# A change to a kernel

A Trainium2 kernel in raw Bass. Each change is traced through the code before it is run; then its result is given, and at the end why.

## The inputs

From the reference program:

~~~python
kernel_name = 'mk_hybrid_d1_jaxref_r8_8e816c'
~~~

The reference program's inputs, by name, type and shape:

~~~text
L0_attn_a_x: float32 [16, 256, 128]
L0_attn_a_Wq: float32 [128, 128]
L0_attn_a_bq: float32 [128]
L0_attn_a_Wk: float32 [128, 128]
L0_attn_a_bk: float32 [128]
L0_attn_a_Wv: float32 [128, 128]
L0_attn_a_bv: float32 [128]
L0_attn_a_Wo: float32 [128, 128]
L0_attn_a_bo: float32 [128]
L0_attn_a_W1: float32 [128, 512]
L0_attn_a_b1: float32 [512]
L0_attn_a_W2: float32 [512, 128]
L0_attn_a_b2: float32 [128]
L0_attn_a_g1: float32 [128]
L0_attn_a_beta1: float32 [128]
L0_attn_a_g2: float32 [128]
L0_attn_a_beta2: float32 [128]
L0_attn_b_Wq: float32 [128, 1024]
L0_attn_b_bq: float32 [1024]
L0_attn_b_Wk: float32 [128, 1024]
L0_attn_b_bk: float32 [1024]
L0_attn_b_Wv: float32 [128, 1024]
L0_attn_b_bv: float32 [1024]
L0_attn_b_Wo: float32 [1024, 128]
L0_attn_b_bo: float32 [128]
L0_ffn_Wqkv: float32 [384, 128]
L0_ffn_bqkv: float32 [384]
L0_ffn_Wo: float32 [128, 128]
L0_ffn_bo: float32 [128]
L0_ffn_g1: float32 [128]
L0_ffn_be1: float32 [128]
L0_ffn_g2: float32 [128]
L0_ffn_be2: float32 [128]
L0_ffn_Wg: float32 [8, 128]
L0_ffn_W1: float32 [8, 128, 512]
L0_ffn_b1: float32 [8, 512]
L0_ffn_W2: float32 [8, 512, 128]
L0_ffn_b2: float32 [8, 128]
~~~

## The kernel

This version passes the check below. Parts that the changes do not touch are left out, as marked.

~~~python
from contextlib import ExitStack
import numpy as np
import concourse.bass as bass
from concourse import mybir
F32 = mybir.dt.float32
I32 = mybir.dt.int32
U32 = mybir.dt.uint32
ALU = mybir.AluOpType
ACT = mybir.ActivationFunctionType
AX = mybir.AxisListType
P = 128
D = 128
S, B = 16, 256
T = S * B
NT = T // P
PAIRS = NT // 2
# ... lines 17 to 50 left out
def after(eng, sem, count):
    if not (isinstance(count, int) and count <= 0):
        eng.wait_ge(sem, count)
def build(nc, A, out):
    ctx = ExitStack()
    with ctx:
# ... lines 57 to 60 left out
        bank = [ctx.enter_context(nc.psum_tensor(f"bank{b}", [P, 512], F32)) for b in range(4)]
# ... lines 62 to 111 left out
        def spin(pe, to, count):
            for _ in range(count):
                nc.tensor.matmul(to[:, 0:2 * P], ones[:, :], ones2, start=True, stop=True)
# ... lines 115 to 261 left out
        X_PARTS = ((0, 2), (2, 4), (4, 16), (16, 32))
        x_back = [sem(f"x_back{n}") for n in range(len(X_PARTS))]
# ... lines 264 to 291 left out
        def _(sp):
            xs = a["x"].rearrange("s (h p) d -> p (s h) d", p=P)
            for n, (lo, hi) in enumerate(X_PARTS):
                sp.dma_start(xa[:, lo:hi, :], xs[:, lo:hi, :]).then_inc(x_back[n], 16)
# ... lines 296 to 313 left out
        hat_kept = sem("hat_kept")
# ... lines 315 to 344 left out
        N_A = len(hats_a)
# ... lines 346 to 358 left out
        hats_b = [dict(width=4 * P, dst=wb_t[:, m, c:c + 4, :], cols=cols_b[:, m, c:c + 4],
                        parts=[(n * P, P, [(wb_raw[:, m, (c + n) * P:(c + n + 1) * P], centre[:, :])])
                               for n in range(4)]) for m in range(3) for c in (0, 4)]
        N_T = N_A + len(hats_f) + len(hats_b)
        for c in (0, 4):
            hats_b.append(dict(width=4 * P, dst=wk[:, c * P:(c + 4) * P], after=N_T,
                               turns=[(n * P, wb_t[:, 1, c + n, :], ident[:, :]) for n in range(4)]))
        for h0 in (0, 1, 8, 9):
            lo = DB * (h0 % 2)
            hats_b.append(dict(width=4 * P, dst=vo[:, h0:h0 + 7:2, :], scale=DB ** -0.5,
                               parts=[(n * P, P, [(wb_t[lo:lo + DB, 2, h0 // 2 + n, :], wb_o[lo:lo + DB, h0 // 2 + n, :])])
                                      for n in range(4)]))
        N_F = N_A + len(hats_f)
        N_HATS = N_F + len(hats_b)
        def hat_bank(n):
            if N_A <= n < N_A + HATS_FIRST:
                return bank[1 + n % 3]
            if N_A <= n < N_F:
                return bank[1 + n % 2]
            return bank[(HAT_BANK if n < N_A else HAT_BANK_B)[n % 2]]
        def hat_products(pe, jobs, first):
            for n, job in enumerate(jobs, first):
                to = hat_bank(n)
                back = 2 if N_A + 2 <= n < N_A + HATS_FIRST else 1
                after(pe, hat_kept, max(n - back, job.get("after", 0)))
                for at, lhsT, eye in job.get("turns", []):
                    last = nc.tensor.transpose(to[:, at:at + lhsT.shape[0]], lhsT, eye)
                for at, w, factors in job.get("parts", []):
                    for m, (lhsT, rhs) in enumerate(factors):
                        last = nc.tensor.matmul(to[:, at:at + w], lhsT, rhs, start=(m == 0), stop=(m == len(factors) - 1))
                last.then_inc(hat_done, 1)
        def with_bias(job):
            return "rows" in job or "cols" in job
        def hat_copies(eng, jobs, first, of_vector=False):
            for n, job in enumerate(jobs, first):
                if with_bias(job) != of_vector:
                    continue
                eng.wait_ge(hat_done, n + 1)
                after(eng, hat_kept, n)
                src = hat_bank(n)[:, 0:job["width"]]
                dst = job["dst"]
                def shaped(x):
                    return x.rearrange("p (n d) -> p n d", n=dst.shape[1]) if len(dst.shape) == 3 else x
                if "rows" in job:
                    copy = nc.vector.scalar_tensor_tensor(out=dst, in0=shaped(job["rows"]), scalar=ROW, in1=shaped(src),
                                                          op0=ALU.mult, op1=ALU.add)
                elif "cols" in job:
                    copy = nc.vector.tensor_tensor(dst, shaped(src), job["cols"].unsqueeze(2).to_broadcast([P, 4, P]),
                                                   ALU.add)
                else:
                    copy = nc.scalar.activation(dst, shaped(src), ACT.Copy, scale=job.get("scale", 1.0))
                copy.then_inc(hat_kept, 1)
        @on("tensor")
        def _(pe):
            pe.wait_ge(const_step, 2)
            spin(pe, bank[7], 5)
# ... lines 415 to 417 left out
            hat_products(pe, hats_a[:1], 0)
        @on("scalar")
        def _(act):
            hat_copies(act, hats_a[:1], 0)
# ... lines 422 to 433 left out
        TT, QM, KV, ND, WO, W2B = bank[0], bank[1], bank[2], bank[3], bank[6][:, 0:256], bank[7][:, 0:256]
# ... lines 435 to 449 left out
        def _(pe):
            g = a_s
            pe.wait_ge(hat_kept, 1)
            def body(i, s, has, lap):
# ... lines 454 to 459 left out
                if i == 5:
                    pe.wait_ge(folds_made, 1)
                    hat_products(pe, hats_a[1:], 1)
                if has(7):
                    p = i - 7
                    if p == 0:
                        pe.wait_ge(hat_kept, N_A)
# ... lines 467 to 478 left out
                if has(2):
                    p = i - 2
                    if i < 4:
                        spin(pe, bank[4], 1)
# ... lines 483 to 502 left out
                if has(0):
                    if i < 4:
                        spin(pe, bank[4], 3)
# ... lines 506 to 519 left out
                if has(4):
# ... lines 521 to 525 left out
                    for t in range(2):
                        cut = slice(t * P, (t + 1) * P)
                        last = nc.tensor.matmul(WO[:, cut], att_t[:, p % 3, cut], wa_o[:, :], start=True, stop=True)
# ... lines 529 to 546 left out
                if has(0):
                    if i < 4:
                        spin(pe, bank[4], 1)
# ... lines 550 to 555 left out
                if i == PAIRS + 7:
                    pe.wait_ge(w_o_in, 16 * len(loads_o))
                    hat_products(pe, hats_f[:3], N_A)
            pipeline(pe, PAIRS, 10, 1, body, PAIRS)
            hat_products(pe, hats_f[3:HATS_FIRST], N_A + 3)
        @on("scalar")
        def _(act):
            g = a_s
            def body(i, s, has, lap):
# ... lines 565 to 630 left out
                if i == 5:
                    hat_copies(act, hats_a[1:], 1)
                if i == PAIRS + 8:
                    hat_copies(act, hats_f[:3], N_A)
                if i == PAIRS + 9:
                    hat_copies(act, hats_f[3:6], N_A + 3)
# ... lines 637 to 641 left out
        def _(dve):
# ... lines 643 to 648 left out
            def body(i, s, has, lap):
# ... lines 650 to 678 left out
                if has(7):
# ... lines 680 to 683 left out
                    nc.vector.tensor_tensor(r1[:, p % 3, :, :], WO.rearrange("p (t d) -> p t d", t=2), xz[:, p % 4, :, :],
# ... lines 685 to 711 left out
                if has(0):
                    for n, (lo, hi) in enumerate(X_PARTS):
                        if lo <= 2 * i < hi:
                            dve.wait_ge(x_back[n], 16)
# ... lines 716 to 740 left out
                if i == PAIRS + 13:
                    dve.wait_ge(w_o_in, 16 * len(loads_o))
                    hat_copies(dve, hats_f[6:7], N_A + 6, of_vector=True)
# ... lines 744 to 815 left out
        def _(dve):
            hat_copies(dve, hats_f[7:HATS_FIRST], N_A + 7, of_vector=True)
# ... lines 818 to 833 left out
        def clear_p(dve, hats):
            dve.wait_ge(hat_kept, hats)
# ... lines 836 to 839 left out
        r_step, tabled = (sem("r_" + k) for k in ("step", "tabled"))
# ... lines 841 to 848 left out
        def early_list(dve, n, part):
# ... lines 850 to 855 left out
            elif part == 2:
# ... lines 857 to 862 left out
            elif part == 3:
                dve.wait_ge(r_step, made + 4)
                nc.vector.tensor_reduce(out=full_ends[:, :], in_=ends_1[:, :, :], axis=AX.X, op=ALU.add).then_inc(r_step, 1)
            elif part == 4:
# ... lines 867 to 869 left out
            elif part == 5:
# ... lines 871 to 873 left out
            elif part == 6:
# ... lines 875 to 877 left out
            elif part == 7:
                dve.wait_ge(r_step, made + 8)
                nc.vector.tensor_reduce(out=first_f[:, 0:EARLY], in_=rows_1[:, :, :], axis=AX.X, op=ALU.max).then_inc(r_step, 1)
            elif part == 8:
                dve.wait_ge(r_step, made + 9)
                nc.vector.tensor_copy(first_row[:, 0:EARLY], first_f[:, 0:EARLY]).then_inc(tabled, 1)
                nc.vector.tensor_reduce(out=owner_f[:, 0:EARLY], in_=passed_1[:, :, 1:], axis=AX.X, op=ALU.add).then_inc(r_step, 1)
            elif part == 9:
                dve.wait_ge(r_step, made + 10)
                nc.vector.tensor_copy(owner[:, 0:EARLY], owner_f[:, 0:EARLY]).then_inc(tabled, 1)
                nc.vector.memset(owner[:, ET:], 0)
                nc.vector.memset(drop[:, 0:DROP + EARLY], 0.0)
        def other_list(dve, n, part):
# ... lines 891 to 901 left out
            elif part == 1:
# ... lines 903 to 908 left out
            elif part == 2:
# ... lines 910 to 913 left out
            elif part == 3:
# ... lines 915 to 920 left out
            elif part == 4:
# ... lines 922 to 924 left out
            elif part == 5:
# ... lines 926 to 929 left out
            elif part == 6:
# ... lines 931 to 933 left out
            elif part == 7:
                dve.wait_ge(r_step, made + 13)
                nc.vector.tensor_copy(first_row[:, EARLY:], first_f[:, EARLY:]).then_inc(tabled, 1)
                nc.vector.tensor_copy(owner[:, EARLY:ET], owner_f[:, EARLY:]).then_inc(tabled, 1)
            elif part == 8:
                dve.wait_ge(tabled, n * 4 + 4)
# ... lines 940 to 942 left out
            elif part == 9:
# ... lines 944 to 956 left out
        VB = [bank[3], bank[4], bank[5]]
        AHEAD, ACT_RELU = 3, 9
        def turn_tile(pe, n, k):
            pe.wait_ge(loaded[k], times(k, ZS, n) + 16)
            nc.tensor.transpose(VB[k][:, 256:256 + P], zs(k)[:, 0:D], ident[:, :]).then_inc(e_s["turned"], 1)
# ... lines 962 to 974 left out
        def output_tile(pe, n, k):
# ... lines 976 to 979 left out
            for m in range(FC):
                nc.tensor.matmul(VB[k][:, 0:P], hid_e[:, k, m, :], we_t[:, k, F + m * P:F + (m + 1) * P],
                                 start=(m == 0), stop=False)
            nc.tensor.matmul(VB[k][:, 0:P], zt[:, k, 0, 0:P], we_t[:, k, 2 * F:], start=False, stop=True).then_inc(g["v"], 1)
# ... lines 984 to 987 left out
        def rows_turned(act, n, k):
            act.wait_ge(e_s["turned"], n * ET + k + 1)
            nc.scalar.activation(zt[:, k, 0, 0:P], VB[k][:, 256:256 + P], ACT.Copy, bias=HAT).then_inc(e_s["zt"], 1)
# ... lines 991 to 995 left out
        def second_matrix(dve, n, k):
            e = dve.value_load(owner[0:1, bass.ds(k, 1)], min_val=0, max_val=E - 1)
            nc.vector.tensor_copy(we_t[:, k, F:], we[:, bass.ds(e, 1), F:].rearrange("p a n -> p (a n)")).then_inc(e_s["w2"], 1)
        def attention_block(n, src_dram, stored_before):
            o, ob, os_, oa = n * PAIRS, n * M_BODIES, n * (MEANS_BY_DVE + 9), n * (2 * PAIRS - MEANS_BY_DVE)
            TT, QV, KB, SB, WO, AV, GB, RB = (bank[k] for k in range(8))
# ... lines 1002 to 1004 left out
            def _(sp):
# ... lines 1006 to 1009 left out
                for k, (lo, hi) in enumerate(G_PARTS):
                    sp.dma_start(xa[:, lo:hi, :], rows[:, lo:hi, :]).then_inc(x_back[k], 16)
# ... lines 1012 to 1020 left out
                            .then_inc(p_in[c], 16)
                pipeline(sp, PAIRS, 1, 1, body, PAIRS)
            @on("tensor")
            def _(pe):
                g = m_s
                def body(i, s, has, lap):
                    if has(1):
                        p = i - 1
                        if i == 1:
                            spin(pe, WO, 1)
                        pe.wait_ge(g["zt0"], o + p + 1)
                        after(pe, g["q"], o + p)
                        after(pe, g["v"], o + p)
                        nc.tensor.matmul(QV[:, 0:256], wf_qkv[:, 0:D], zt_m[:, p % 6, :], start=True, stop=True)
                        for t in range(2):
                            last = nc.tensor.matmul(QV[:, 256 + t * P:256 + (t + 1) * P], zt_m[:, p % 6, t * P:(t + 1) * P],
                                                    wf_qkv[:, 2 * D:], start=True, stop=True)
                        last.then_inc(g["qv"], 1)
                    if has(0):
                        pe.wait_ge(g["z0"], o + i + 1)
                        after(pe, g["zt0"], o + i)
                        after(pe, g["zt1"], o + i - 6)
                        for t in range(2):
                            last = nc.tensor.transpose(TT[:, t * P:(t + 1) * P], z1[:, i % 3, t, :], ident[:, :])
                        last.then_inc(g["turned0"], 1)
                    if has(8):
# ... lines 1047 to 1052 stand in the diff
                        if p == K_SEEN:
                            nc.tensor.matmul(RB[:, 2 * E:3 * E], ones[:, :], gone[:, c, 0, :], start=True, stop=True)
                        nc.tensor.matmul(RB[:, 0:2 * E], lower[:, :], hot[:, c, :, :].rearrange("p t e -> p (t e)"),
                                         start=True, stop=False)
                        nc.tensor.matmul(RB[:, 0:2 * E], ones[:, :], gone[:, c, :, :].rearrange("p t e -> p (t e)"),
                                         start=False, stop=True).then_inc(g["rank"], 1)
                    if has(7):
                        p = i - 7
                        if i == PAIRS + 6:
                            turn_tile(pe, n, 2)
                        pe.wait_ge(g["zt1"], o + p + 1)
                        after(pe, g["gate_read"], o + p)
                        for t in range(2):
                            last = nc.tensor.matmul(GB[:, t * E:(t + 1) * E], zg_t[:, p % 3, t * P:(t + 1) * P], wg[:, :],
                                                    start=True, stop=True)
                        last.then_inc(g["gate"], 1)
                    if n == 0 and i == PAIRS + 1:
                        pe.wait_ge(g["v"], o + PAIRS)
                    hat_products(pe, *hats_between(n, i))
                    if has(5):
                        p = i - 5
                        pe.wait_ge(g["att_t"], o + p + 1)
                        after(pe, g["wo_kept"], o + p)
                        for t in range(2):
                            cut = slice(t * P, (t + 1) * P)
                            nc.tensor.matmul(WO[:, cut], att_t[:, p % 3, cut], wf_o[:, :], start=True, stop=False)
                            last = nc.tensor.matmul(WO[:, cut], zt_m[:, p % 6, cut], rf0[:, :], start=False, stop=True)
                        last.then_inc(g["wo"], 1)
                    if has(1):
                        p, c = i - 1, (i - 1) % 3
                        pe.wait_ge(g["q"], o + p + 1)
                        pe.wait_ge(g["k"], o + p + 1)
                        pe.wait_ge(g["kd"], o + p + 1)
                        after(pe, g["own"], 2 * (o + p))
                        for t in range(2):
                            for q in range(4):
                                at = t * P + 32 * q
                                last = nc.tensor.matmul(SB[32 * q:32 * q + 32, t * P:(t + 1) * P], q_s[:, c, at:at + 32],
                                                        k_x[:, c, :, at:at + 32], start=True, stop=True)
                        last.then_inc(g["s"], 1)
                    if has(0):
                        pe.wait_ge(g["zt0"], o + i + 1)
                        after(pe, g["k"], o + i)
                        after(pe, g["kd"], o + i)
                        nc.tensor.matmul(KB[:, 0:256], wf_qkv[:, D:2 * D], zt_m[:, i % 6, :], start=True,
                                         stop=True).then_inc(g["kk"], 1)
                    if has(6):
# ... lines 1100 to 1110 stand in the diff
                        for t in range(2):
                            last = nc.tensor.transpose(TT[:, 256 + t * P:256 + (t + 1) * P], pay[:, p % PAYS, t, 0:D], ident[:, :])
                        last.then_inc(g["turned1"], 1)
                    if has(4):
                        p, c = i - 4, (i - 4) % 3
                        pe.wait_ge(p_in[c], uses(p, 3, 64))
                        pe.wait_ge(g["v"], o + p + 1)
                        after(pe, g["att_t"], o + p)
                        for t in range(2):
                            for h in range(HM):
                                last = nc.tensor.matmul(AV[DM * h:DM * (h + 1), t * P:(t + 1) * P],
                                                        v_m[:, p % 6, t, DM * h:DM * (h + 1)], p_t[:, c, :, t * HM + h, :],
                                                        start=True, stop=True)
                        last.then_inc(g["att"], 1)
# ... lines 1125 to 1131 stand in the diff
                    spin(pe, WO, 5)
                pipeline(pe, PAIRS, 9, 1, body, PAIRS)
                nc.tensor.matmul(GB[:, 0:E], ones[:, :], gone[:, LAST, 1, :], start=True, stop=False)
                nc.tensor.matmul(GB[:, 0:E], ones[:, :], hot[:, LAST, 1, :], start=False, stop=True).then_inc(totals, 1)
            @on("scalar")
            def _(act):
                g = m_s
                def body(i, s, has, lap):
                    if has(6):
                        p = i - 6
                        act.wait_ge(g["att"], o + p + 1)
                        after(act, g["wo"], o + p - 2)
                        nc.scalar.activation(att_t[:, p % 3, :], AV[:, 0:256], ACT.Copy).then_inc(g["att_t"], 1)
                    if has(3):
                        p = i - 3
                        act.wait_ge(g["centred"], o + p + 1)
                        nc.scalar.activation(s16[:, p % 3, :, :], s16[:, p % 3, :, :], ACT.Exp).then_inc(g["exp"], 1)
                    if has(2):
                        p, c = i - 2, (i - 2) % 3
                        act.wait_ge(g["qv"], o + p + 1)
                        after(act, g["s"], o + p - 2)
                        nc.scalar.activation(q_s[:, c, :], QV[:, 0:256], ACT.Copy, scale=DM ** -0.5).then_inc(g["q"], 1)
                    if has(1):
                        p = i - 1
                        act.wait_ge(g["turned0"], o + p + 1)
                        after(act, g["wo"], o + p - 5)
# ... lines 1158 to 1173 left out
                    if has(6):
                        p = i - 6
                        act.wait_ge(g["wo"], o + p + 1)
                        nc.scalar.activation(tmp[:, p % 3, :, :].rearrange("p t d -> p (t d)"), WO[:, 0:256],
# ... lines 1178 to 1190 left out
                    if has(1):
# ... lines 1192 to 1196 left out
                        for h in range(2):
                            rows_h = slice(DM * h, DM * (h + 1))
                            last = nc.scalar.activation(k_x[rows_h, c, h, :], KB[rows_h, 0:256], ACT.Copy)
                        last.then_inc(g["k"], 1)
                    hat_copies(act, *hats_between(n, i - 1))
                    if i == PAIRS + 5:
                        act.wait_ge(tabled, n * 4 + 2)
                        if n == 0:
                            act.wait_ge(hat_kept, N_F)
# ... lines 1206 to 1217 left out
                if n == 0:
                    act.wait_ge(hat_kept, N_A + 4)
                    nc.scalar.activation(p_t[:, :, :, :].rearrange("p a q g k -> p (a q g k)"),
                                         zero[:, 0:1].to_broadcast([P, 3 * P * 2 * HM]), ACT.Copy).then_inc(p_cleared, 1)
                pipeline(act, PAIRS, 8, 1, body, PAIRS)
            @on("vector")
            def _(dve):
                g = m_s
                def body(i, s, has, lap):
                    scores = SB[:, 0:2 * HM * 32].rearrange("p (g two k) -> p g two k", two=2, k=16)
                    logits = GB[:, 0:2 * E].rearrange("p (t e) -> p t e", t=2)
                    weight = rank_w[:, :].unsqueeze(1).to_broadcast([P, 2, E])
                    if has(13):
                        p = i - 13
                        dve.wait_ge(g["best"], 2 * (o + p) + 2)
                        nc.vector.tensor_tensor(hot[:, p % 3, :, :], weight, best[:, :].unsqueeze(2).to_broadcast([P, 2, E]),
                                                ALU.is_equal).then_inc(g["gone0"], 1)
                    if has(8):
                        c = (i - 8) % 3
                        dve.wait_ge(g["sum"], 3 * (o + i - 8) + 2)
                        nc.vector.tensor_tensor(inv2[:, c, :, :], inv[:, c, :].unsqueeze(2).to_broadcast([P, 2 * HM, 2]),
                                                pmask[:, :].unsqueeze(1).to_broadcast([P, 2 * HM, 2]),
                                                ALU.mult).then_inc(g["sum"], 1)
                    if has(13):
                        p, c = i - 13, (i - 13) % 3
                        dve.wait_ge(g["gone0"], o + p + 1)
                        nc.vector.tensor_tensor(gone[:, c, 1, :], gone[:, c, 0, :], hot[:, c, 0, :],
                                                ALU.add).then_inc(g["hot"], 1)
# ... lines 1246 to 1251 stand in the diff
                        bn([tmp[:, p % 3, 0, :], tmp[:, p % 3, 1, :]], p % 3, 2, g["stats1"])
                    if has(7):
                        p = i - 7
                        dve.wait_ge(g["s"], o + p + 1)
                        nc.vector.tensor_scalar_mul(s16[:, p % 3, :, :], scores[:, :, 0, :], pmask[:, 0:1]).then_inc(g["own"], 1)
                    if has(8):
                        p, c = i - 8, (i - 8) % 3
                        dve.wait_ge(g["sum"], 3 * (o + p) + 3)
                        nc.vector.tensor_tensor(p_x[:, c, :, :, :],
                                                s16[:, c, :, :].unsqueeze(2).to_broadcast([P, 2 * HM, 2, 16]),
                                                inv2[:, c, :, :].unsqueeze(3).to_broadcast([P, 2 * HM, 2, 16]),
                                                ALU.mult).then_inc(g["prob"], 1)
                    if has(7):
                        p, c = i - 7, (i - 7) % 3
                        dve.wait_ge(g["own"], 2 * (o + p) + 1)
                        nc.vector.scalar_tensor_tensor(out=s16[:, c, :, :], in0=scores[:, :, 1, :], scalar=pmask[:, 1:2],
                                                       in1=s16[:, c, :, :], op0=ALU.mult, op1=ALU.add).then_inc(g["own"], 1)
                    if has(11):
                        p, c = i - 11, (i - 11) % 3
                        dve.wait_ge(g["stats1"], o + p + 1)
                        after(dve, g["step"], os_ + min(p + 7, MEANS_BY_DVE + 9))
                        if p >= MEANS_BY_DVE:
                            after(dve, g["rstd"], ob + p + 7)
                            after(dve, g["shift"], ob + p + 7)
                        for k in (2, 3):
# ... lines 1277 to 1296 left out
                    if has(6):
# ... lines 1298 to 1302 left out
                        nc.vector.tensor_tensor(k_x[2 * DM:, c, 2:4, :], KB[2 * DM:, 0:256].unsqueeze(1).to_broadcast([2 * DM, 2, 256]),
                                                k_mask[2 * DM:, :].unsqueeze(2).to_broadcast([2 * DM, 2, 256]),
                                                ALU.mult).then_inc(g["kd"], 1)
                    if has(13):
# ... lines 1307 to 1310 left out
                        elif p == K_SEEN + 2:
# ... lines 1312 to 1332 left out
                    elif i == 14 + K_SEEN:
                        early_list(dve, n, 5)
                        early_list(dve, n, 6)
                    elif i == 15 + K_SEEN:
# ... lines 1337 to 1351 left out
                    if has(1):
                        p, c = i - 1, (i - 1) % 3
                        dve.wait_ge(g["stats0"], o + p + 1)
                        after(dve, g["step"], os_ + p - 2)
                        for k in (0, 1):
                            last = nc.vector.bn_aggr(mvs[:, c, k, :], stats[:, c, k, :])
                        last.then_inc(g["agg0"], 1)
                    if has(12):
                        p = i - 12
                        dve.wait_ge(g["seen"], o + p + 1)
                        nc.vector.tensor_reduce(out=best[:, :], in_=seen[:, :, :], axis=AX.X, op=ALU.max).then_inc(g["best"], 1)
                    if has(11):
                        p = i - 11
                        nc.vector.tensor_copy(pay[:, p % PAYS, :, 2 * D:].rearrange("p t a -> p (t a)").bitcast(U32),
                                              token[:, p * 2:(p + 1) * 2])
                        if p >= PAY_X_BY_DVE:
                            nc.vector.tensor_tensor(pay[:, p % PAYS, :, D:2 * D], both(xa, p),
                                                    b2f[:, :].unsqueeze(1).to_broadcast([P, 2, D]), ALU.add).then_inc(g["pay_x"], 1)
                    if has(7):
                        p, c = i - 7, (i - 7) % 3
                        dve.wait_ge(g["sum"], 3 * (o + p) + 1)
                        nc.vector.reciprocal(inv[:, c, :], sums[:, c, :]).then_inc(g["sum"], 1)
                    if has(0):
                        for k, (lo, _) in enumerate(G_PARTS):
                            if 2 * i == lo:
                                dve.wait_ge(x_back[k], 16 * (2 * n + 2))
# ... lines 1378 to 1391 stand in the diff
                    dve.wait_ge(tokens_made, 1)
                nc.vector.memset(hot[:, 2, 1, :], 0.0).then_inc(cleared, 1)
                nc.vector.tensor_copy(gone[:, 2, 1, :], rooms_row[:, :]).then_inc(cleared, 1)
                dve.wait_ge(cleared, 2 * n + 2)
                pipeline(dve, PAIRS, 14, 1, body, PAIRS)
            @on("gpsimd")
            def _(pool):
                g = m_s
                def body(i, s, has, lap):
                    if has(0) or has(9):
                        w, c = slice(0 if has(0) else 2, 4 if has(9) else 2), i % 3
                        if has(0):
                            pool.wait_ge(g["agg0"], oa + i + 1)
                            after(pool, g["z0"], o + i - 2)
                        if has(9):
                            pool.wait_ge(g["agg1"], o + i - 8)
                            after(pool, g["z1"], o + i - 11)
                        if i - 9 < MEANS_BY_DVE:
                            nc.gpsimd.tensor_tensor(var_m[:, c, w], mvs[:, c, w, 1], eps4[:, w], ALU.add)
                            nc.gpsimd.tensor_tensor(nmean[:, c, w], mvs[:, c, w, 0], minus4[:, w], ALU.mult).then_inc(g["step"], 1)
                            pool.wait_ge(g["step"], os_ + i + 1)
                        nc.gpsimd.tensor_tensor(rstd[:, c, w], var_m[:, c, w], half_neg[:, w], ALU.pow).then_inc(g["rstd"], 1)
                        pool.wait_ge(g["rstd"], ob + i + 1)
                        nc.gpsimd.tensor_tensor(shift[:, c, w], nmean[:, c, w], rstd[:, c, w], ALU.mult).then_inc(g["shift"], 1)
                    if has(8) and i - 8 < PAY_X_BY_DVE:
                        p = i - 8
# ... lines 1418 to 1432 left out
        def experts(n, target):
# ... lines 1434 to 1440 left out
            def _(pool):
                g = e_s
                def body(i, s, has, lap):
                    if has(4) and not isinstance(i, int):
# ... lines 1445 to 1450 left out
                    if has(4):
                        c = (s - 4) % 3
                        if isinstance(i, int):
# ... lines 1454 to 1460 left out
            def _(sp):
                g = e_s
                sp.wait_ge(tabled, n * 4 + 1)
# ... lines 1464 to 1466 left out
                def body(i, s, has, lap):
                    if isinstance(i, int) and i in ZS_OVER_PAY:
                        sp.wait_ge(sorted_[ZS_OVER_PAY[i] % PAYS], scattered(ZS_OVER_PAY[i]))
                    if isinstance(i, int) and i < ZS:
# ... lines 1471 to 1474 left out
                    if isinstance(i, int) and i == EARLY:
                        sp.wait_ge(tabled, n * 4 + 3)
# ... lines 1477 to 1482 left out
            def _(pe):
                g = e_s
                def body(i, s, has, lap):
                    c, c1, c2 = s % 3, (s - 1) % 3, (s - 2) % 3
                    if isinstance(i, int) and i < AHEAD:
# ... lines 1488 to 1506 left out
                    if has(2):
# ... lines 1508 to 1511 left out
                        for m in range(FC):
                            nc.tensor.matmul(VB[c2][:, 0:P], hid_e[:, c2, m, :], we_t[:, c2, F + m * P:F + (m + 1) * P],
                                             start=(m == 0), stop=False)
                        nc.tensor.matmul(VB[c2][:, 0:P], zt[:, c2, 0, 0:P], we_t[:, c2, 2 * F:], start=False,
# ... lines 1516 to 1518 left out
            def _(act):
                g = e_s
                def body(i, s, has, lap):
                    c, c1 = s % 3, (s - 1) % 3
                    if isinstance(i, int) and i < AHEAD:
# ... lines 1524 to 1531 left out
                    if isinstance(i, int) and AHEAD <= i <= ACT_RELU:
                        relu_half(act, n, i - 1, "b")
                    if has(0):
                        after(act, g["hid_b"], o + i - 1)
                        if isinstance(i, int) and i + 1 == EARLY:
                            act.wait_ge(tabled, n * 4 + 4)
# ... lines 1538 to 1540 left out
            def _(dve):
                g = e_s
                def body(i, s, has, lap):
                    c, c1 = s % 3, (s - 1) % 3
                    if isinstance(i, int) and i < AHEAD:
                        return
                    if isinstance(i, int) and i == EARLY:
                        dve.wait_ge(tabled, n * 4 + 4)
                    if has(0):
                        e = dve.value_load(owner[0:1, bass.ds(i, 1)], min_val=0, max_val=E - 1)
                    if has(3):
                        dve.wait_ge(g["v"], o + i - 2)
                        nc.vector.bn_stats(stats[:, c, 0, :], VB[c][:, 0:P]).then_inc(g["stats"], 1)
                        dve.wait_ge(g["stats"], o + i - 2)
                    if has(1) and not (isinstance(i, int) and i <= ACT_RELU):
                        dve.wait_ge(g["hid_b"], o + i)
                        nc.vector.tensor_scalar_max(hid_e[:, c1, 2:4, :], HB_[:, 0:256].rearrange("p (m t) -> p m t", m=2),
                                                    0.0).then_inc(g["relu_b"], 1)
                    if has(3):
                        nc.vector.bn_aggr(mv[:, c, :], stats[:, c, 0, :]).then_inc(g["agg"], 1)
                    if has(4):
                        nc.vector.scalar_tensor_tensor(out=tmp[:, c1, 0, :], in0=VB[c1][:, 0:P], scalar=mv[:, c1, 0:1],
                                                       in1=g2f[:, :], op0=ALU.subtract, op1=ALU.mult).then_inc(g["tmp"], 1)
                    if has(3):
                        dve.wait_ge(g["agg"], o + i - 2)
                        nc.vector.tensor_scalar_add(var_e[:, c, :], mv[:, c, 1:2], EPS).then_inc(g["var"], 1)
                    if has(4):
                        dve.wait_ge(g["tmp"], o + i - 3)
                        if has(7):
                            dve.wait_ge(stored[(s - 7) % 3], lap(7, 3) * 16 + (times((s - 7) % 3, 3, n) + 16))
                        row = zs((s - 4) % ZS)
                        nc.vector.tensor_tensor(dest[:, c1, :], row[:, 2 * D:].bitcast(U32), drop[:, bass.ds(i, 1)], ALU.add).then_inc(g["dest"], 1)
                        dve.wait_ge(g["rstd"], o + i - 3)
                        nc.vector.scalar_tensor_tensor(out=xout[:, c1, 0, :], in0=tmp[:, c1, 0, :],
                                                       scalar=rstd[:, c1, 0:1], in1=row[:, D:2 * D], op0=ALU.mult,
                                                       op1=ALU.add).then_inc(g["y"], 1)
                    if has(0):
                        after(dve, g["v"], o + i - 2)
# ... lines 1579 to 1587 stand in the diff
                "stats0", "agg", "step", "rstd", "shift", "z", "turned", "zt", "gram", "gram_kept", "xw", "xw_kept", "fac", "fac_kept",
                "bo", "m", "m_kept",
                "out", "x3")}
            b_stored = a_stored
            def stored_to(k, count):
                return count + 16 * len(range(k, PAIRS, 3))
            DEPTH, FIRST = 4, 7
            TB, MB, OB = bank[0], bank[1], bank[2]
            XW, FAC = wide[:, 0:1024], wide[:, 1024:2048]
            G_COLS = slice(256, 384)
            @on("sync")
            def _(sp):
                for k in range(3):
                    sp.wait_ge(stored[k], times(k, 3, 1))
                rows = x2_dram[:, :].rearrange("(t p) d -> p t d", p=P)
                for k, (lo, hi) in enumerate(G_PARTS):
                    sp.dma_start(xa[:, lo:hi, :], rows[:, lo:hi, :]).then_inc(x_back[k], 16)
                x3_rows = x3_dram[:, :].rearrange("(h p s) d -> p h s d", p=P, s=S)
                def body(i, s, has, lap):
                    if has(3):
                        sp.wait_ge(b_s["x3"], i - 2)
                        sp.dma_start(x3_rows[:, :, bass.ds(i - 3, 1), :].rearrange("p h a d -> p h (a d)"),
                                     xout[:, s % 3, :, :]).then_inc(b_stored[s % 3], 16)
                pipeline(sp, PAIRS, DEPTH, 3, body, FIRST)
            @on("gpsimd")
            def _(pool):
# ... lines 1614 to 1617 left out
                    after(pool, g["z"], i - 2)
                    nc.gpsimd.tensor_tensor(var_m[:, c, 0:2], mvs[:, c, 0:2, 1], eps4[:, 0:2], ALU.add)
                    nc.gpsimd.tensor_tensor(nmean[:, c, 0:2], mvs[:, c, 0:2, 0], minus4[:, 0:2], ALU.mult).then_inc(g["step"], 1)
                    pool.wait_ge(g["step"], i * 2 + 1)
                    nc.gpsimd.tensor_tensor(rstd[:, c, 0:2], var_m[:, c, 0:2], half_neg[:, 0:2], ALU.pow).then_inc(g["rstd"], 1)
                    pool.wait_ge(g["rstd"], i + 1)
                    nc.gpsimd.tensor_tensor(shift[:, c, 0:2], nmean[:, c, 0:2], rstd[:, c, 0:2], ALU.mult).then_inc(g["step"], 1)
                    pool.wait_ge(g["step"], i * 2 + 2)
                    nc.gpsimd.tensor_tensor(shift[:, c, 0:2], shift[:, c, 0:2], hats[:, 0, 0:2], ALU.add).then_inc(g["shift"], 1)
                pipeline(pool, PAIRS, 1, 3, body, FIRST)
                clear_k(pool, hat_kept, N_HATS)
            @on("tensor")
            def _(pe):
                g = b_s
                def body(i, s, has, lap):
                    c, c1, c2 = ((s - k) % 3 for k in (0, 1, 2))
                    if has(2):
                        pe.wait_ge(g["gram_kept"], i - 1)
                        after(pe, g["xw_kept"], i - 2)
                        for k in range(2):
                            last = nc.tensor.matmul(XW[:, 512 * k:512 * (k + 1)], gram[:, c2, :], wk[:, 512 * k:512 * (k + 1)],
                                                    start=True, stop=True)
                        last.then_inc(g["xw"], 1)
                    if has(1):
                        pe.wait_ge(g["z"], i)
                        after(pe, g["gram_kept"], i - 1)
# ... lines 1644 to 1649 stand in the diff
                        for k in range(HB // 2):
                            last = nc.tensor.matmul(MB[:, 0:P], wb_t[:, 0, k, :], fac[:, c, k, :], start=(k == 0),
                                                    stop=(k == HB // 2 - 1))
                        last.then_inc(g["m"], 1)
                    if has(1):
                        pe.wait_ge(g["zt"], i)
                        for t in range(2):
# ... lines 1657 to 1664 stand in the diff
                            last = nc.tensor.matmul(FAC[lo:lo + DB, (h // 2) * D:(h // 2 + 1) * D],
                                                    xw[:, c2, h * DB:(h + 1) * DB], vo[:, h, :], start=True, stop=True)
                        last.then_inc(g["fac"], 1)
                    if has(3):
                        pe.wait_ge(g["m_kept"], i - 2)
                        after(pe, g["x3"], i - 3)
                        for t in range(2):
                            last = nc.tensor.matmul(OB[:, t * P:(t + 1) * P], zt[:, c, 0, t * P:(t + 1) * P],
                                                    m_sb[:, c, :], start=True, stop=True)
                        last.then_inc(g["out"], 1)
                pipeline(pe, PAIRS, DEPTH, 3, body, FIRST)
            @on("scalar")
            def _(act):
                g = b_s
                def body(i, s, has, lap):
                    c1, c2, c3 = ((s - k) % 3 for k in (1, 2, 3))
                    if has(2):
                        act.wait_ge(g["xw"], i - 1)
                        nc.scalar.activation(xw[:, c2, :], XW, ACT.Copy).then_inc(g["xw_kept"], 1)
# ... lines 1684 to 1697 stand in the diff
                g = b_s
                def body(i, s, has, lap):
                    c, c1, c2 = ((s - k) % 3 for k in (0, 1, 2))
                    if has(0):
                        if isinstance(i, int):
                            for k, (lo, _) in enumerate(G_PARTS):
                                if 2 * i == lo or (i == FIRST - 1 and lo > 2 * i):
                                    dve.wait_ge(x_back[k], 48)
                        bn([tile(xa, i * 2), tile(xa, i * 2 + 1)], c, 0, g["stats0"])
                        dve.wait_ge(g["stats0"], i + 1)
                        after(dve, g["step"], i * 2 - 4)
                    if has(3):
                        dve.wait_ge(g["m"], i - 2)
                        nc.vector.tensor_tensor(m_sb[:, c, :], MB[:, 0:P], bo[:, :], ALU.add).then_inc(g["m_kept"], 1)
                    if has(0):
                        for t in range(2):
                            last = nc.vector.bn_aggr(mvs[:, c, t, :], stats[:, c, t, :])
                        last.then_inc(g["agg"], 1)
                    if has(2):
                        dve.wait_ge(g["fac"], i - 1)
                        nc.vector.tensor_copy(fac[:, c2, :, :].rearrange("p c d -> p (c d)"), FAC).then_inc(g["fac_kept"], 1)
                    if has(3):
                        dve.wait_ge(g["out"], i - 2)
                        after(dve, b_stored[c], stored_to(c, lap(3) * 16))
                        nc.vector.tensor_tensor(xout[:, c, :, :], OB[:, 0:256].rearrange("p (t d) -> p t d", t=2),
                                                both(xa, i - 3), ALU.add).then_inc(g["x3"], 1)
                dve.wait_ge(w_o_in, 16 * len(loads_o))
                nc.vector.tensor_scalar_mul(bo[:, :], bo[:, :], ROW).then_inc(g["bo"], 1)
                dve.wait_ge(g["bo"], 1)
                pipeline(dve, PAIRS, DEPTH, 3, body, FIRST)
                clear_p(dve, N_HATS)
            return [(b_stored[k], stored_to(k, 16 * len(range(k, PAIRS, 3)))) for k in range(3)]
        a_done = [(s_, 16 * len(range(k, PAIRS, 3))) for k, s_ in enumerate(a_stored)]
        attention_block(0, x1_dram, a_done)
        @on("sync")
        def _(sp):
            sp.wait_ge(m_s["s"], PAIRS)
            for m, w in enumerate(("Wq", "Wk", "Wv")):
                sp.dma_start(wb_raw[:, m, :], b[w]).then_inc(wb_in, 16)
        experts(0, x2_dram[:, :])
        @on("tensor")
        def _(pe):
# ... lines 1740 to 1749 stand in the diff
        x3_done = block_b()
        attention_block(1, x3_dram, x3_done)
        experts(1, out[:, :, :].rearrange("s b d -> (s b) d"))
        @on("sync")
        def _(sp):
            for k in range(3):
                sp.wait_ge(stored[k], times(k, 3, 2))
        block = ctx.enter_context(nc.Block())
        @block.sync
        def _(eng):
            for stage in programs["sync"]:
                stage(eng)
        @block.gpsimd
        def _(eng):
            for stage in programs["gpsimd"]:
                stage(eng)
        @block.scalar
        def _(eng):
            for stage in programs["scalar"]:
                stage(eng)
        @block.vector
        def _(eng):
            for stage in programs["vector"]:
                stage(eng)
        @block.tensor
        def _(eng):
# ... lines 1776 to 1789 left out
~~~

## The check

Each version is built for the chip and then run in the instruction-level simulator with its race detector on. The run must end, and the outputs must be finite and agree with the reference within bounds. A version can fail by a data race, a semaphore race, a deadlock, NaN or inf, wrong values, a read of memory that it has not written, or a refusal by the build. The simulator fills memory that was never written with NaN and refuses most reads of bytes that still belong to an earlier tile.

## Change 1, to the kernel above

~~~diff
--- before.py
+++ after.py
@@ -1047,6 +1047,7 @@
                         p, c = i - 8, (i - 8) % 3
                         if i == PAIRS + 7:
                             hidden_tile(pe, n, 1)
+                            spin(pe, VB[1], 1)
                             output_tile(pe, n, 0)
                         pe.wait_ge(g["hot"], o + p + 1)
                         after(pe, g["placed"], o + p)
@@ -1100,11 +1101,12 @@
                         p = i - 6
                         if i == PAIRS + 5:
                             pe.wait_ge(g["wo_kept"], o + PAIRS)
+                            spin(pe, SB, 1)
                             turn_tile(pe, n, 0)
                             turn_tile(pe, n, 1)
                             hidden_tile(pe, n, 0)
-                        elif i > PAIRS and n:
-                            spin(pe, KB, 2)
+                        elif i > PAIRS and (n or i == PAIRS + 4):
+                            spin(pe, SB, 3 if i == PAIRS + 4 else 2)
                         pe.wait_ge(g["z1"], o + p + 1)
                         pe.wait_ge(g["zt0"], o + min(i + 1, PAIRS))
                         after(pe, g["zt1"], o + p)
@@ -1125,7 +1127,9 @@
                 if n == 0:
                     pe.wait_ge(hat_kept, N_A + HATS_FIRST)
                     pe.wait_ge(a_s["r2"], PAIRS)
-                    spin(pe, WO, 4)
+                    spin(pe, WO, 8)
+                    pe.wait_ge(x_back[0], 16 * (2 * n + 2))
+                    spin(pe, WO, 5)
                 else:
                     spin(pe, WO, 10)
                     pe.wait_ge(x_back[0], 16 * (2 * n + 2))
@@ -1246,6 +1250,14 @@
                     if n == 0 and i == PAIRS + 7:
                         dve.wait_ge(w_o_in, 16 * (len(loads_o) + 1))
                     hat_copies(dve, *hats_between(n, i - 6), of_vector=True)
+                    if i == PAIRS + 11:
+                        dve.wait_ge(tabled, n * 4 + 2)
+                        if n == 0:
+                            dve.wait_ge(hat_kept, N_F)
+                        second_matrix(dve, n, 0)
+                        second_matrix(dve, n, 1)
+                    if i == PAIRS + 12:
+                        second_matrix(dve, n, 2)
                     if has(11):
                         p = i - 11
                         dve.wait_ge(g["wo_kept"], o + p + 1)
@@ -1378,14 +1390,6 @@
                             elif 2 * i < lo < 2 * i + 2:
                                 dve.wait_ge(x_back[k], 16 * (2 * n + 2))
                         bn([tile(xa, i * 2), tile(xa, i * 2 + 1)], i % 3, 0, g["stats0"])
-                    if i == PAIRS + 11:
-                        dve.wait_ge(tabled, n * 4 + 2)
-                        if n == 0:
-                            dve.wait_ge(hat_kept, N_F)
-                        second_matrix(dve, n, 0)
-                        second_matrix(dve, n, 1)
-                    if i == PAIRS + 12:
-                        second_matrix(dve, n, 2)
                 if n > 0:
                     dve.wait_ge(totals, n)
                 else:
@@ -1579,9 +1583,12 @@
                         nc.vector.tensor_copy(we_t[:, c, F:], we[:, bass.ds(e, 1), F:].rearrange("p a n -> p (a n)"))\
                             .then_inc(g["w2"], 1)
                     if isinstance(i, int):
-                        if i < AHEAD + 5:
-                            other_list(dve, n, 2 * (i - AHEAD))
-                            other_list(dve, n, 2 * (i - AHEAD) + 1)
+                        if i == AHEAD:
+                            other_list(dve, n, 0)
+                            other_list(dve, n, 1)
+                            other_list(dve, n, 2)
+                        elif i < AHEAD + 8:
+                            other_list(dve, n, i - AHEAD + 2)
                 pipeline(dve, ET, 5, ZS, body, FIRST)
         def block_b():
             b_s = {k: sem("b_" + k) for k in (
@@ -1644,6 +1651,10 @@
                         for t in range(2):
                             last = nc.tensor.transpose(TB[:, t * P:(t + 1) * P], z1[:, c1, t, :], ident[:, :])
                         last.then_inc(g["turned"], 1)
+                    if isinstance(i, int) and i == 1:
+                        hat_products(pe, hats_b[9:10], N_F + 9)
+                    if isinstance(i, int) and i == 2:
+                        hat_products(pe, hats_b[11:12], N_F + 11)
                     if has(3):
                         pe.wait_ge(g["fac_kept"], i - 2)
                         after(pe, g["m_kept"], i - 3)
@@ -1657,8 +1668,12 @@
                             last = nc.tensor.matmul(TB[:, G_COLS], z1[:, c1, t, :], z1[:, c1, t, :], start=(t == 0),
                                                     stop=(t == 1))
                         last.then_inc(g["gram"], 1)
+                    if isinstance(i, int) and i == 1:
+                        hat_products(pe, hats_b[10:11], N_F + 10)
                     if has(2):
                         pe.wait_ge(g["xw_kept"], i - 1)
+                        if isinstance(i, int) and i == 2:
+                            pe.wait_ge(hat_kept, N_HATS)
                         after(pe, g["fac_kept"], i - 2)
                         for h in range(HB):
                             lo = DB * (h % 2)
@@ -1684,14 +1699,22 @@
                     if has(1):
                         act.wait_ge(g["turned"], i)
                         nc.scalar.activation(zt[:, c1, 0, :], TB[:, 0:256], ACT.Copy).then_inc(g["zt"], 1)
+                        if isinstance(i, int) and i == 1:
+                            hat_copies(act, hats_b[9:10], N_F + 9)
+                        if isinstance(i, int) and i == 2:
+                            hat_copies(act, hats_b[11:12], N_F + 11)
                         act.wait_ge(g["gram"], i)
                         nc.scalar.activation(gram[:, c1, :], TB[:, G_COLS], ACT.Copy).then_inc(g["gram_kept"], 1)
+                        if isinstance(i, int) and i == 1:
+                            hat_copies(act, hats_b[10:11], N_F + 10)
                     if has(0):
                         act.wait_ge(g["shift"], i + 1)
                         for t in range(2):
                             last = nc.scalar.activation(z1[:, s % 3, t, :], tile(xa, i * 2 + t), ACT.Identity,
                                                         bias=shift[:, s % 3, t:t + 1], scale=rstd[:, s % 3, t:t + 1])
                         last.then_inc(g["z"], 1)
+                    if isinstance(i, int) and i == 0:
+                        hat_copies(act, hats_b[8:9], N_F + 8)
                 pipeline(act, PAIRS, DEPTH - 1, 3, body, FIRST)
             @on("vector")
             def _(dve):
@@ -1740,10 +1763,10 @@
             pe.wait_ge(wb_in, 16 * 3)
             hat_products(pe, hats_b[:2], N_F)
             spin(pe, bank[0], 4)
-            hat_products(pe, hats_b[2:], N_F + 2)
+            hat_products(pe, hats_b[2:9], N_F + 2)
         @on("scalar")
         def _(act):
-            hat_copies(act, hats_b, N_F)
+            hat_copies(act, hats_b[:8], N_F)
         @on("vector")
         def _(dve):
             hat_copies(dve, hats_b, N_F, of_vector=True)
~~~

### Trace

1. Hunks in order.
 - PE has(8): `spin(pe, VB[1], 1)` at i = PAIRS+7, bank[4].
 - PE has(6): `spin(pe, SB, 1)` at PAIRS+5. The filler spins move from KB (bank[2]) to SB (bank[3]), three at PAIRS+4 and also for n = 0.
 - PE start, n = 0: spins of WO (bank[4]) around a wait on `x_back[0]`.
 - DVE attention: the `second_matrix` group moves earlier in the same body (`tabled`, `hat_kept`, `we_t`).
 - DVE experts: `other_list` parts are spread over more trips.
 - block_b PE: jobs 9, 10, 11 of `hats_b` enter trips 1 and 2, with a wait `hat_kept >= N_HATS` before FAC.
 - block_b ACT: copies 8 to 11 enter trips 0 to 2.
 - The stage before block_b is cut to products `[2:9]` and ACT copies `[:8]`.

2. `spin(pe, VB[1], 1)` writes bank[4] columns 0:256. Could ACT still be reading there? `rows_turned` reads `VB[k][:, 256:256 + P]` and then increments `e_s["zt"]`. `hidden_tile(pe, n, 1)` stands just before; its lines are left out, though it needs zt of tile 1. The WO readers ended with `pe.wait_ge(g["wo_kept"], o + PAIRS)` at PAIRS+5. No fault is visible.

3. `spin(pe, SB, 1)` at PAIRS+5 follows that same wait. `wo_kept` of pair 15 depends on wo, att_t, att and p_in, hence on prob, which DVE makes after both `own` reads of SB for pair 15. The wait on `wo_kept` closes this one.

4. The filler: `elif i > PAIRS and (n or i == PAIRS + 4): spin(pe, SB, 3 if i == PAIRS + 4 else 2)`. PAIRS = 16. For n = 0 it runs only at i = 20. By then has(5) has waited for `att_t` of pair 15 (p = i-5), which follows prob 15 and both own reads. Safe for n = 0.

5. For n = 1 it runs at i = 17, 18, 19, 20. Is SB free at i = 17? The last scores are written in has(1), p = i-1 = 15, at i = 16: `nc.tensor.matmul(SB[...` with `last.then_inc(g["s"], 1)`. SB is a single buffer with columns 0:256 in use, exactly what the spin overwrites. Its readers are DVE has(7), p = i-7: pair 15 is read at DVE trip 22 by `tensor_scalar_mul(s16..., scores[:, :, 0, :], ...)` and by the `scalar_tensor_tensor` over `scores[:, :, 1, :]`, each incrementing `own`. The only PE wait on `own` is `after(pe, g["own"], 2 * (o + p))` in has(1), which does not execute at i = 17 because p would be 16.

6. Do other PE waits before the spin at i = 17 cover DVE trip 22's reads?
 - has(8), p = 9: `pe.wait_ge(g["hot"], o + p + 1)`. DVE raises `hot` for pair 9 in has(13) at trip 22. That is the same trip, but the `hot` instruction stands above both has(7) reads, with the bn of `tmp` and others between. So trip 21 is known finished, and own(15) is not.
 - has(7), p = 10: zt1 of pair 10, whose statistics come from DVE has(11) at trip 21. Its `gate_read` count o+10 concerns gates of pair 9, which feed `best` at trip 21. Neither reaches own(15).
 - has(5), p = 12: `att_t` of pair 12 comes from ACT trip 18. Program order on ACT puts exp of pair 14 (trip 17) before it, so own(14) is covered. exp of pair 15 stands after att_t in ACT trip 18, so own(15) is not.
 - has(1) and has(0) do not run. The `z1` and `zt0` waits stand after the spin.
 The scores of pair 15 can therefore be overwritten by ones products before or while DVE reads them.

7. Was the old KB target covered? KB's readers are ACT `k` and DVE `kd`, and has(1) of pair 15 at i = 16 waited for `k` and `kd` at o+16. KB was ordered; SB carries exactly the result made from it and has no such wait. The Trainium skill's PSUM page says a matmul write and a VectorE read of one bank × quadrant at once raise PSUM_COLLISION, so even disjoint columns would not help; here the same bytes are hit.

8. Opening spins for n = 0: after `a_s["r2"] >= PAIRS` WO was already spun four times. The wait `x_back[0] >= 32` matches the second load on that semaphore, and sync issues it without needing this PE stage. Harmless.

9. `second_matrix` at trip 27 now stands before the body's `early_list` calls. If the part incrementing `tabled` to n*4+2 were issued in trip 27, DVE would block itself. K_SEEN and those lines are left out, so this stays undecided.

10. `other_list`: i = 3 gives parts 0, 1, 2; i = 4 gives 3; i = 8 gives 7; i = 10 gives 9. Part 7 raises `tabled` toward n*4+4, which DVE awaits at i = EARLY, so EARLY must exceed 8, and the experts' FIRST must exceed 10. Both values are left out.

11. block_b hats. Job 9 waits `hat_kept` N_F+8 (copies through 7), which ACT and DVE made earlier. Copy 8 on ACT trip 0 follows z 1, and product 8 precedes block_b. Job 10 needs copy 8. Copy 10 follows gram 1, and z 2 follows copy 10. At trip 2 job 11 needs copy 9; copy 11 stands after zt 2, which PE needs for gram 2. Then PE waits N_F+12 = N_HATS, met by copy 11. There is no cycle. `vo` is read only after that wait, and `wk` is covered by job 9's wait. HAT_BANK_B is left out: FAC's banks would be guarded by the N_HATS wait, XW's would not.

12. Weighing: the SB spin in attention block 1 at i = 17 against DVE's reads for pair 15 has no ordering on any path in the printed lines. The race detector should flag it as a PE write against a DVE read in bank[3]; wrong scores are the possible consequence, ranked behind it. The undecided points in steps 9 to 11 rest on unseen constants. The forecast is a data race.

Verdict before the run: it fails with a data race (chance of passing: 12 in 100).

### Result

The version failed with a data race.

~~~text
PsumBankConflict: PSUM bank conflict (core 0): PE WRITE(bank3) and the earlier DVE READ(bank3) both use PSUM bank 3, partitions 0-31, and nothing orders them: the earlier instruction is DVE instruction #1695 and engine PE is only synchronized with DVE instructions through #1690.
Prior Instruction I-8737 : DVE TensorScalarPtr wait:S[m_own]>=63 out=[dt.float32@late_set+1792:[[6144, 128], [1, 128]]] in=[dt.float32@bank3_set+16:[[512, 128], [32, 8], [1, 16]], dt.float32@pmask_set+1:[[2, 128], [1, 1]], dt.float32@late_set+1792:[[6144, 128], [1, 128]]] op0=AluOpType.mult reverse0=False op1=AluOpType.add reverse1=False apply_transpose=False is_tensor_scalar_addr=False is_scalar_tensor_tensor=True is_tensor_tensor_scan=False negate_second_output=False  update:S[m_own]++1
Current Instruction I-13429 :  PE Matmult out=[dt.float32@bank3_set:[[512, 128], [1, 256]]] in=[dt.float32@ones_set:[[128, 128], [0, 2], [1, 128]], dt.float32@ones_set:[[128, 128], [1, 128]]] start_tensor_calc=True stop_tensor_calc=True tile_size=(128, 128) tile_position=(0, 0) 
~~~

## Trying a fix

Steps 5 and 6 found it: `S[m_own]>=63` is 2 * (16 + 15) + 1, pair 15's second score read for n = 1, DVE #1695. PE's cover ends at #1690, likely pair 9's `hot`. The filler must wait for `own` to reach 2 * (o + PAIRS).

~~~diff
--- before.py
+++ after.py
@@ -1107,4 +1107,5 @@
                             hidden_tile(pe, n, 0)
                         elif i > PAIRS and (n or i == PAIRS + 4):
+                            pe.wait_ge(g["own"], 2 * (o + PAIRS))
                             spin(pe, SB, 3 if i == PAIRS + 4 else 2)
                         pe.wait_ge(g["z1"], o + p + 1)
~~~

Count 64 for n = 1 orders both reads of pair 15 before the first filler; count 32 does so for n = 0. A deadlock is unlikely: PE's next wait, `z1` of pair 11, already appears to need statistics that DVE aggregates after those reads. The `SB` spin at PAIRS+5 follows as well. The remaining risk is a hidden fault in the tail of block 1, though the matching n = 0 code ran before the message. Chance of passing: 89 in 100.

The patched version passed the check.

The pass confirms that the wait on `own` orders the filler after pair 15's reads and brings no deadlock in the simulator; a chip was not tried. The patch cures the fault and keeps `SB` and the spin counts. It gives up running the i = 17 filler over those reads. At i = 18 to 20 the wait adds nothing, as PE has by then awaited later work of DVE. That the `z1` wait already covers those reads rests partly on left-out lines.

## Why change 1 failed

The rule comes from the message: two engines' accesses to one PSUM bank and the same partitions need an order between them. Before the change the filler wrote `KB`, bank 2, whose readers of pair 15 PE had awaited through `k` and `kd` in has(1) at i = 16.

A chip would be exposed too (not run): the PSUM page of the Trainium skill says an overlapping write and read raise `PSUM_COLLISION` with wrong data, and the scores could be overwritten.

The trace in hindsight. The forecast was right. Steps 5 and 6 decided it, and both hold.

Step 2 leaned on the unprinted `hidden_tile`; steps 9, 10 and 11 left K_SEEN, EARLY, FIRST and HAT_BANK_B open. The patched version adds one wait, keeps the rest of the change and passed, so in the simulator the moved `second_matrix`, the spread `other_list` and the block_b hats hold together, as does SB at i = 20. No run tested any of them alone, and no second fault was named.

To carry over. When a filler matmul is moved to another PSUM bank, find each other engine's last access, read or write, to that bank on the same partitions and check, for each trip in which the filler runs, that a wait already passed on PE covers that access; the waits that covered the old bank need not cover the new one.
